# Double-buffering the forward-transpose PSUM area and moving the residual add of the first GNN combine phase from per-group to per-chunk handoffs across PE, DVE and SP

A Trainium2 kernel in raw Bass, reviewed for correctness before it was run.

## The reference

~~~python
import numpy as np
import jax
import jax.numpy as jnp
def _softmax(x, axis=-1):
    return jax.nn.softmax(x, axis=axis)
def _gelu(x):
    return jax.nn.gelu(x, approximate=True)
def _silu(x):
    return jax.nn.silu(x)
def _sigmoid(x):
    return jax.nn.sigmoid(x)
def _layernorm(x, axis=-1, eps=1e-05):
    m = jnp.mean(x, axis=axis, keepdims=True)
    v = jnp.var(x, axis=axis, keepdims=True)
    return (x - m) / jnp.sqrt(v + eps)
def _scatter_add(tgt, idx, src, axis=0):
    return tgt.at[idx].add(src)
def _segment_sum(src, seg, n):
    return jax.ops.segment_sum(src, seg, n)
kernel_name = 'mk_gnn_ffn_d1_gnn_r8_598445'
def setup_inputs(seed: int=0):
    np.random.seed(seed)
    _w = jnp.asarray
    def _rec_inputs():
        import jax
        import jax.numpy as jnp
        _gk = jax.random.key(seed)
        x = -0.0002117 + 1 * jax.random.normal(jax.random.fold_in(_gk, 1), (6250, 256), jnp.float32)
        _s = jax.random.randint(jax.random.fold_in(_gk, 2), (50000,), 0, 6250, jnp.int32)
        _d = jax.random.randint(jax.random.fold_in(_gk, 3), (50000,), 0, 6250, jnp.int32)
        _loop = jnp.arange(6250, dtype=jnp.int32)
        src = jnp.concatenate([_s, _d, _loop])
        dst = jnp.concatenate([_d, _s, _loop])
        _o = jnp.argsort(dst, stable=True)
        src = src[_o]
        dst = dst[_o]
        return (x, src, dst)
    x, src, dst = _rec_inputs()
    def _L0_gnn_setup():
        import jax, jax.numpy as jnp
        import numpy as np
        N_NODES = 12500
        CHANNELS = 256
        REDUCTION = 4
        K = 2
        N_EDGES = 400000
        def _gcn_conv(x, edge_index, W, b):
            N = x.shape[0]
            loop = jnp.arange(N, dtype=edge_index.dtype)
            src = jnp.concatenate([edge_index[0], loop])
            dst = jnp.concatenate([edge_index[1], loop])
            deg = jax.ops.segment_sum(jnp.ones_like(dst, dtype=x.dtype), dst, num_segments=N)
            dis = jnp.where(deg > 0, jax.lax.rsqrt(deg), 0.0)
            norm = dis[src] * dis[dst]
            h = x @ W
            agg = jax.ops.segment_sum(h[src] * norm[:, None], dst, num_segments=N)
            return agg + b
        key = jax.random.key(seed)
        k1, k2, k3, k4 = jax.random.split(key, 4)
        hid = CHANNELS // REDUCTION
        x = jax.random.normal(k1, (N_NODES, CHANNELS), dtype=jnp.float32)
        edge_index = jax.random.randint(k2, (2, N_EDGES), 0, N_NODES, dtype=jnp.int64)
        W1 = jax.random.normal(k3, (CHANNELS, hid), dtype=jnp.float32) / np.sqrt(CHANNELS)
        b1 = jnp.zeros((hid,), dtype=jnp.float32)
        W2 = jax.random.normal(k4, (hid, 2 * K * CHANNELS), dtype=jnp.float32) / np.sqrt(hid)
        b2 = jnp.zeros((2 * K * CHANNELS,), dtype=jnp.float32)
        return {'x': x, 'edge_index': edge_index, 'W1': W1, 'b1': b1, 'W2': W2, 'b2': b2}
    _L0_gnn_all = _L0_gnn_setup()
    _L0_gnn_in = {k: v for k, v in _L0_gnn_all.items() if k in ('W1', 'b1', 'W2', 'b2')}
    del _L0_gnn_all
    def _L0_ffn_setup():
        import jax, jax.numpy as jnp
        import numpy as np
        B, S, H, F, E, K = (8, 512, 256, 512, 16, 2)
        EPS = 1e-05
        key = jax.random.key(seed)
        ks = jax.random.split(key, 9)
        sc = 0.02
        return {'x': jax.random.normal(ks[0], (B, S, H), dtype=jnp.float32), 'gate_w': jax.random.normal(ks[1], (H, E), dtype=jnp.float32) * sc, 'gate_b': jnp.zeros((E,), dtype=jnp.float32), 'w1': jax.random.normal(ks[2], (E, H, F), dtype=jnp.float32) * sc, 'b1': jnp.zeros((E, F), dtype=jnp.float32), 'w2': jax.random.normal(ks[3], (E, F, H), dtype=jnp.float32) * sc, 'b2': jnp.zeros((E, H), dtype=jnp.float32), 'gamma': jnp.ones((H,), dtype=jnp.float32), 'beta': jnp.zeros((H,), dtype=jnp.float32)}
    _L0_ffn_all = _L0_ffn_setup()
    _L0_ffn_in = {k: v for k, v in _L0_ffn_all.items() if k in ('gate_w', 'gate_b', 'w1', 'b1', 'w2', 'b2', 'gamma', 'beta')}
    del _L0_ffn_all
    return {'x': x, 'src': src, 'dst': dst, 'L0_gnn_W1': _L0_gnn_in['W1'], 'L0_gnn_b1': _L0_gnn_in['b1'], 'L0_gnn_W2': _L0_gnn_in['W2'], 'L0_gnn_b2': _L0_gnn_in['b2'], 'L0_ffn_gate_w': _L0_ffn_in['gate_w'], 'L0_ffn_gate_b': _L0_ffn_in['gate_b'], 'L0_ffn_w1': _L0_ffn_in['w1'], 'L0_ffn_b1': _L0_ffn_in['b1'], 'L0_ffn_w2': _L0_ffn_in['w2'], 'L0_ffn_b2': _L0_ffn_in['b2'], 'L0_ffn_gamma': _L0_ffn_in['gamma'], 'L0_ffn_beta': _L0_ffn_in['beta']}
def reference(x, src, dst, L0_gnn_W1, L0_gnn_b1, L0_gnn_W2, L0_gnn_b2, L0_ffn_gate_w, L0_ffn_gate_b, L0_ffn_w1, L0_ffn_b1, L0_ffn_w2, L0_ffn_b2, L0_ffn_gamma, L0_ffn_beta):
    import jax
    import jax.numpy as jnp
    def _L0_gnn_ref(x, edge_index, W1, b1, W2, b2):
        import jax, jax.numpy as jnp
        import numpy as np
        N_NODES = 12500
        CHANNELS = 256
        REDUCTION = 4
        K = 2
        N_EDGES = 400000
        def _gcn_conv(x, edge_index, W, b):
            N = x.shape[0]
            loop = jnp.arange(N, dtype=edge_index.dtype)
            src = jnp.concatenate([edge_index[0], loop])
            dst = jnp.concatenate([edge_index[1], loop])
            deg = jax.ops.segment_sum(jnp.ones_like(dst, dtype=x.dtype), dst, num_segments=N)
            dis = jnp.where(deg > 0, jax.lax.rsqrt(deg), 0.0)
            norm = dis[src] * dis[dst]
            h = x @ W
            agg = jax.ops.segment_sum(h[src] * norm[:, None], dst, num_segments=N)
            return agg + b
        k = K
        C = x.shape[1]
        theta = _gcn_conv(x, edge_index, W1, b1)
        theta = jax.nn.relu(jnp.mean(theta, axis=0))
        theta = theta @ W2 + b2
        theta = 2.0 * jax.nn.sigmoid(theta) - 1.0
        lambdas = jnp.array([1.0] * k + [0.5] * k, dtype=x.dtype)
        init_v = jnp.array([1.0] + [0.0] * (2 * k - 1), dtype=x.dtype)
        coefs = theta.reshape(C, 2 * k) * lambdas + init_v
        out = x[:, :, None] * coefs[None, :, :k] + coefs[None, :, k:]
        return jnp.max(out, axis=-1)
    def _L0_ffn_ref(x, gate_w, gate_b, w1, b1, w2, b2, gamma, beta):
        import jax, jax.numpy as jnp
        import numpy as np
        B, S, H, F, E, K = (8, 512, 256, 512, 16, 2)
        EPS = 1e-05
        gate_logits = x @ gate_w + gate_b
        topk_vals, topk_idx = jax.lax.top_k(gate_logits, K)
        topk_w = jax.nn.softmax(topk_vals, axis=-1)
        h = jax.nn.relu(jnp.einsum('bsh,ehf->bsef', x, w1) + b1)
        expert_out = jnp.einsum('bsef,efh->bseh', h, w2) + b2
        sel = jnp.take_along_axis(expert_out, topk_idx[:, :, :, None], axis=2)
        moe = jnp.sum(topk_w[..., None] * sel, axis=2)
        y = x + moe
        mu = jnp.mean(y, axis=-1, keepdims=True)
        var = jnp.var(y, axis=-1, keepdims=True)
        return (y - mu) / jnp.sqrt(var + EPS) * gamma + beta
    edge_index = jnp.stack([src, dst])
    x = x + _L0_gnn_ref(_layernorm(x, axis=-1), edge_index, L0_gnn_W1, L0_gnn_b1, L0_gnn_W2, L0_gnn_b2)
    x = x + _L0_ffn_ref(_layernorm(x, axis=-1)[None], L0_ffn_gate_w, L0_ffn_gate_b, L0_ffn_w1, L0_ffn_b1, L0_ffn_w2, L0_ffn_b2, L0_ffn_gamma, L0_ffn_beta)[0]
    return x
_drawn_inputs = setup_inputs
def setup_inputs(seed=0):
    import zlib
    import numpy as np
    out = dict(_drawn_inputs(seed))
    spreads = {'L0_gnn_b1': (0.0, 0.325),
     'L0_gnn_b2': (0.0, 0.1),
     'L0_ffn_gate_b': (0.0, 0.297),
     'L0_ffn_b1': (0.0, 0.8),
     'L0_ffn_b2': (0.0, 0.279),
     'L0_ffn_gamma': (1.0, 0.2),
     'L0_ffn_beta': (0.0, 0.1)}
    factors = {'L0_gnn_W1': 8.0}
    for name, (base, spread) in spreads.items():
        noise = np.random.default_rng([zlib.crc32(name.encode()), seed]).standard_normal(out[name].shape)
        drawn = base * np.exp(spread * noise) if base else spread * noise
        out[name] = jnp.asarray(drawn.astype(out[name].dtype))
    for name, factor in factors.items():
        out[name] = (out[name] * factor).astype(out[name].dtype)
    return out
~~~

## The kernel before

This version passed the check below.

Parts that the change does not touch are left out, as marked.

~~~python
import concourse.bass as bass
from concourse import mybir
from contextlib import ExitStack
P = 128
N, C = 6250, 256
EDGES = 106250
HID = 64
E, F = 16, 512
NT = -(-N // P)
LAST = N - (NT - 1) * P
EPS = 1e-5
EC = EDGES // P
ETAIL = EDGES - EC * P
GC = 32
NCH = 832
NG = NCH // GC
LO_BITS = 7
PAD_SRC = 8191
LOD, KA, KB = 98, 8, 8
HD = KA * KB
KT = LOD + KA + KB
DIV_MUL, DIV_SHIFT = 10700, 20
PAD_DST = LOD * (HD + 4)
LAG = 8
BLK = -(-NCH // P)
GT = 7
NGT = NT // GT
# ... lines 28 to 31 left out
NDG = len(DG)
# ... lines 33 to 44 left out
NFG, FT = len(FG), max(n for _, n in FG)
YBUFS, SBUFS = 4, 3
CAP = 6400
MT = (2 * N + E * (P - 1)) // P
XROWS = E * CAP
WCOLS = 2 * C * F // P
W2COLS = C * F // P
W1BUFS = 4
XW = C + 5
XBUFS, OBUFS = 4, 3
XNBUFS = 3
X_AT = E * WCOLS * 4 - 2 * GT * C * 4
TRASH = 2 * NT * P
# ... lines 58 to 60 left out
def build(nc, x, src, dst, gW1, gb1, gW2, gb2, gate_w, gate_b, w1, b1, w2, b2, gamma, beta, out):
    fp32, bf16, fp16 = mybir.dt.float32, mybir.dt.bfloat16, mybir.dt.float16
    i32, u32 = mybir.dt.int32, mybir.dt.uint32
    ALU = mybir.AluOpType
    ACT = mybir.ActivationFunctionType
    AX = mybir.AxisListType
    ds = bass.ds
    ctx = ExitStack()
    with ctx:
        def sb(name, shape, dt):
            return ctx.enter_context(nc.sbuf_tensor(name, shape, dt))
        def sem(name):
            return ctx.enter_context(nc.semaphore(name))
        key_rows = nc.dram_tensor("key_rows", (3, NCH, P), fp16, kind="Internal").ap()
        dis_lin = nc.dram_tensor("dis_lin", (NT * P,), fp32, kind="Internal").ap()
        xs = nc.dram_tensor("xs", (XROWS + P, XW), fp32, kind="Internal").ap()
        ys = nc.dram_tensor("ys", (TRASH + MT * P, C), fp32, kind="Internal").ap()
        W = sb("W", [P, E * WCOLS], fp32)
        XH = sb("XH", [P, NT, C], fp32)
        RB = 14336
        R = sb("R", [P, RB // 4], fp32)
# ... lines 82 to 101 left out
        EARLY = 4
# ... lines 103 to 149 left out
        D_AT = E * W2COLS * 4 + W1BUFS * 2 * F * 4
# ... lines 151 to 233 left out
        SLOT = sb("SLOT", [P, NT, 2], fp32)
# ... lines 235 to 254 left out
        PS = ctx.enter_context(nc.psum_tensor("PS", [P, 8, 512], fp32))
# ... lines 256 to 261 left out
        def linker(eng, signal, start=0):
            state = [start, 0]
            def link(ins):
                state[1] += 1
                ins.then_inc(signal, 1)
                eng.wait_ge(signal, state[0] + state[1])
            def rebase(base):
# ... lines 269 to 343 left out
        B_DEG, B_ACC, B_G, B_ROWS, B_DIS, B_R = 0, 0, 1, 2, 3, 4
        N_CONSTS = 16
        N_TABLES = 3
        NSLOT = 4 * NG
        xin_in = [sem("xin_in0"), sem("xin_in1")]
        turned1 = sem("turned1")
        affined = sem("affined")
        maxed = sem("maxed")
        returned = sem("returned")
        x_added = sem("x_added")
        dve2 = sem("dve2")
        var2 = sem("var2")
# ... lines 356 to 372 left out
        zrows_set = sem("zrows_set")
        rstd2 = sem("rstd2")
        tab_ready = sem("tab_ready")
        tab_turned = sem("tab_turned")
        tables_out = sem("tables_out")
        def x_loads(g):
            return 16 * (g // 2 + 1) + (16 if g == NDG - 1 else 0)
        def sends(g):
            return 16 * 2 * sum(DG[h][1] for h in range(g % XNBUFS, g + 1, XNBUFS))
        def pad_row(eng, e):
            row = eng.value_load(pad_i[0:1, e:e + 1], min_val=0, max_val=XROWS - P)
            eng.dma_start(xs[ds(row, P), :], zrows).then_inc(pads_in, 16)
        TA = PS[:, 0:2, :].rearrange("p b c -> p (b c)").rearrange("p (j k m) -> p j k m", k=2, m=P)
        TB = PS[:, 2:6, :].rearrange("p b c -> p (b c)").rearrange("p (t c) -> p t c", c=C)
        x3_in = [sem(f"x3_in{b}") for b in range(XBUFS)]
        w1_in = [sem(f"w1_in{b}") for b in range(W1BUFS)]
        rows_in = sem("rows_in")
        b2_in = sem("b2_in")
        x_turned = sem("x_turned")
        xt_copied = sem("xt_copied")
        mm1_done = sem("mm1_done")
        relu_act = sem("relu_act")
        relu_dve = sem("relu_dve")
        mm2_done = sem("mm2_done")
        ratio_ready = sem("ratio_ready")
        denom_ready = sem("denom_ready")
# ... lines 399 to 425 left out
        with nc.Block() as block:
            @block.gpsimd
            def _(pool):
                pool.memset(XH[96:P, NT - 1, :], 0.0).then_inc(pads_set, 1)
                pool.wait_ge(pads_set, 1)
                pool.memset(dst_i[:, EC:NCH], PAD_DST).then_inc(pads_set, 1)
# ... lines 432 to 434 left out
                made = [0]
                def const(ins):
                    ins.then_inc(consts_set, 1)
                    made[0] += 1
                const(pool.memset(ident[:, :], 0.0))
                const(pool.memset(identb[:, :], 0.0))
                const(pool.memset(zerob[:, :], 0.0))
                pool.wait_ge(consts_set, made[0])
                for m in (identb, ident):
                    const(pool.affine_select(out=m[:, :], in_=m[:, :], compare_op=ALU.not_equal, fill=1.0,
                                             base=0, pattern=[[-1, P]], channel_multiplier=1))
# ... lines 446 to 497 left out
                nc.gpsimd.memset(zrows[:, C + 4:C + 5], 1.0e6).then_inc(zrows_set, 1)
                for g in range(NDG):
                    t, n = DG[g]
                    pool.wait_ge(slots_ready, g + 1)
                    for j in range(n):
# ... lines 503 to 525 left out
                def add_beta(t):
                    if t == 0:
                        pool.wait_ge(rows_in, 32)
                    nc.gpsimd.tensor_tensor(XH[:, t, :], XH[:, t, :], beta_bc, ALU.add).then_inc(beta_added, 1)
                    pool.wait_ge(beta_added, t + 1)
                def send(t):
# ... lines 532 to 544 left out
            def _(sp):
# ... lines 546 to 550 left out
                for k in range(NGT):
                    full = GT if k < NGT - 1 else GT - 1
                    sp.dma_start(XH[:, k * GT:k * GT + full, :],
                                 x[k * GT * P:(k * GT + full) * P, :].rearrange("(t p) c -> p t c", p=P)
                                 ).then_inc(x_in_sem[k], 16)
                sp.dma_start(XH[0:LAST, NT - 1, :], x[(NT - 1) * P:N, :]).then_inc(x_in_sem[NGT - 1], 16)
                sp.wait_ge(rows_copied, 6)
                for s in range(3):
                    sp.dma_start(key_rows[s, 0:(BLK - 1) * P, :].rearrange("(b q) m -> q b m", q=P),
                                 rowsT[:, s, 0:BLK - 1, :]).then_inc(rows_stored, 16)
                    sp.dma_start(key_rows[s, (BLK - 1) * P:NCH, :],
                                 rowsT[0:NCH - (BLK - 1) * P, s, BLK - 1, :]).then_inc(rows_stored, 16)
                sp.wait_ge(rows_stored, 96)
                def load_keys(g):
                    for s, a, b in ((0, 0, LOD), (1, LOD, LOD + KA), (2, LOD + KA, KT)):
                        sp.dma_start(keys[a:b, g % 2, :],
                                     key_rows[s, g * GC:(g + 1) * GC, :].rearrange("c m -> (c m)")
                                     .partition_broadcast(b - a)).then_inc(key_in[g % 2], 16)
                def load_x(g):
                    t, n = DG[g]
                    full = n if g < NDG - 1 else n - 1
                    if g >= 2:
                        sp.wait_ge(x_added, g - 1)
                    sp.dma_start(x_in[:, g % 2, 0:full, :], x[t * P:(t + full) * P, :].rearrange("(t p) c -> p t c", p=P)
                                 ).then_inc(xin_in[g % 2], 16)
                    if g == NDG - 1:
                        sp.dma_start(x_in[0:LAST, g % 2, n - 1, :], x[(NT - 1) * P:N, :]).then_inc(xin_in[g % 2], 16)
                load_keys(0)
                load_keys(1)
                for e in range(EARLY_W2):
                    load_expert(sp, e, weights_in)
                sp.wait_ge(gW2_turned, 1)
                for g in range(2, NG):
                    sp.wait_ge(oht_ready, g - 1)
                    load_keys(g)
# ... lines 586 to 588 left out
                for e in range(EARLY_W2, E):
                    load_expert(sp, e, weights_in)
                for g in range(2, NDG):
                    load_x(g)
                    if g == 2:
# ... lines 594 to 609 left out
                for b in range(XNBUFS):
                    sp.wait_ge(xn_sent[b], sends(max(g for g in range(NDG) if g % XNBUFS == b)))
                sp.wait_ge(pads_in, 16 * (E + 1))
                for t in range(XBUFS):
# ... lines 614 to 655 left out
            def _(act):
# ... lines 657 to 675 left out
                summed, meaned, passed = {}, {}, []
                def step(ins):
                    ins.then_inc(ln_step, 1)
                    steps[0] += 1
                def junk_row():
# ... lines 681 to 684 left out
                def sums(k):
                    act.wait_ge(x_in_sem[k], 16 if k < NGT - 1 else 32)
                    for t in range(k * GT, (k + 1) * GT):
                        out_row = junk_row()
                        step(act.activation(out_row, XH[:, t, :], ACT.Copy, accum_out=lnsum[:, t:t + 1]))
                    summed[k] = steps[0]
                def means(k):
# ... lines 692 to 695 left out
                def squares(k):
                    act.wait_ge(ln_step, meaned[k])
                    for t in range(k * GT, (k + 1) * GT):
                        out_row = junk_row()
                        step(act.activation(out_row, XH[:, t, :], ACT.Square, bias=nmean[:, t:t + 1],
                                            accum_out=lnsq[:, t:t + 1]))
                for k in range(NGT):
# ... lines 703 to 725 left out
                for n in range(NSLOT):
# ... lines 727 to 738 left out
                    while normalised < NT and normalised * (NSLOT - 8) < (n - 3) * NT:
                        t = normalised
                        act.activation(XH[:, t, :], XH[:, t, :], ACT.Identity, bias=nmr[:, t:t + 1],
                                       scale=rstd[:, t:t + 1]).then_inc(xhat_ready, 1)
                        normalised += 1
# ... lines 744 to 750 left out
                act.wait_ge(small_in, 80)
                act.activation(th[:, :], PS[0:HID, 3, 0:1], ACT.Relu, bias=gb1_col[:, :],
                               scale=1.0 / N).then_inc(th_ready, 1)
                act.wait_ge(z_ready, 1)
                act.activation(zcol[:, :, :], zcol[:, :, :], ACT.Sigmoid).then_inc(sig_ready, 1)
                def affine(q):
                    g, j0, n = CH[q]
                    act.wait_ge(turned1, q + 1)
                    if q >= 2:
                        act.wait_ge(returned, q - 1)
                    for k in range(2):
                        for into, s, c in ((bra, 0, 2), (brb, 1, 3)):
                            last = act.activation(into[q % 2][:, k, 0:n, :], TA[:, 0:n, k, :], ACT.Identity,
                                                  bias=coef[:, k, c:c + 1], scale=coef[:, k, s:s + 1])
                    last.then_inc(affined, 1)
                def root2(g):
                    t, n = DG[g]
                    act.wait_ge(var2, g + 1)
                    act.activation(sd[:, t:t + n], tmpa[:, t:t + n], ACT.Sqrt).then_inc(sd2, 1)
                def normalise(g):
                    t, n = DG[g]
                    act.wait_ge(norm2, g + 1)
                    if g >= XNBUFS:
                        act.wait_ge(xn_sent[g % XNBUFS], sends(g - XNBUFS))
                    act.activation(xn[:, g % XNBUFS, 0:n, C + 4], tokc[:, t:t + n], ACT.Copy).then_inc(token_set, 1)
# ... lines 776 to 782 left out
                    for j in range(n):
                        act.activation(xn[:, g % XNBUFS, j, 0:C], XH[:, t + j, :], ACT.Identity, bias=nmr[:, t + j:t + j + 1],
                                       scale=rstd[:, t + j:t + j + 1]).then_inc(xn_ready, 1)
                        if j >= 3 and j % 2 == 1:
# ... lines 787 to 791 left out
                act.activation(warm[:, 1:2], ones1[:, :], ACT.Sqrt).then_inc(warmed, 1)
                for q in GCH[1]:
                    affine(q)
                for g in range(NDG):
                    root2(g)
                    normalise(g)
                    for q in GCH[g + 2] if g + 2 < NDG else ():
                        affine(q)
                act.wait_ge(pads_ready, 1)
# ... lines 801 to 851 left out
                def hat(g):
# ... lines 853 to 856 left out
                    for j in range(FG[g][1]):
                        act.activation(y_hat[u][:, j, :], y_sum(g, j), ACT.Identity, bias=nm4[:, u, j:j + 1],
                                       scale=rs4[:, u, j:j + 1]).then_inc(hat_ready, 1)
                root(0)
                for g in range(NFG):
                    hat(g)
                    if g + 1 < NFG:
                        root(g + 1)
            @block.tensor
            def _(pe):
                def turn1(q):
                    g, j0, n = CH[q]
                    if q >= 1:
                        pe.wait_ge(affined, q)
                    for j in range(n):
                        for k in range(2):
                            last = nc.tensor.transpose(TA[:, j, k, :], XH[:, DG[g][0] + j0 + j, k * P:(k + 1) * P], ident[:, :])
                    last.then_inc(turned1, 1)
                pe.wait_ge(consts_set, N_CONSTS)
                pe.wait_ge(dst_split, 4)
                for s, values in enumerate((dlo, da, db)):
                    turned = PS[:, B_ROWS + s, :].bitcast(bf16).rearrange("p (b m) -> p b m", m=P)
                    for b in range(BLK):
                        cols = min(P, NCH - b * P)
                        last = nc.tensor.transpose(turned[0:cols, b, :], values[:, b * P:b * P + cols], identb[:, :])
                    last.then_inc(rows_turned, 1)
                for g in range(NG):
                    pe.wait_ge(deg_onehots, g + 1)
                    for c in range(GC):
                        last = nc.tensor.matmul(PS[0:HD, B_DEG, 0:LOD], oh_hi[g % 2][:, c // 2, :, c % 2],
                                                oh_lo[g % 2][:, c // 2, 0:LOD, c % 2],
                                                start=(g == 0 and c == 0), stop=(g == NG - 1 and c == GC - 1))
                    last.then_inc(deg_free, 1)
                pe.wait_ge(deg_copied, 1)
                nc.tensor.transpose(PS[0:LOD, B_G, 0:HD], degT[0:HD, :], ident[0:HD, 0:HD]).then_inc(deg_turned, 1)
                pe.wait_ge(dis_ready, 1)
                nc.tensor.transpose(PS[0:HD, B_DIS, 0:LOD], disA[0:LOD, :], ident[0:LOD, 0:LOD]).then_inc(dis_turned, 1)
                pe.wait_ge(table_ready, 1)
                pe.wait_ge(tables_set, N_TABLES)
                def rows_of(n):
# ... lines 897 to 901 left out
                    for h in range(2):
                        at = (8 * i + 4 * h) * P
                        last = nc.tensor.matmul(PS[0:2 * HD, B_R + 2 * (n % 2) + h, :], table[0:KT, :],
                                                oh_t[0:KT, g % 2, at:at + 4 * P], start=True, stop=True)
                    last.then_inc(rows_out, 1)
                def values_of(n):
# ... lines 908 to 911 left out
                    for c in range(8):
                        at = 2 * (8 * i + c)
                        last = nc.tensor.matmul(PS[:, B_G + g % 2, at:at + 2], masked[0:2 * HD, n % 3, c * P:(c + 1) * P],
                                                sel[0:2 * HD, :], start=True, stop=True)
                    last.then_inc(masked_free, 1)
                def scatter(n):
# ... lines 918 to 920 left out
                    for c in range(8 * i, 8 * i + 8):
                        last = nc.tensor.matmul(PS[0:2 * NT, B_ACC, 0:P],
                                                weighted[g % 2][:, c // 2, :, c % 2],
                                                oh_lo[g % 2][:, c // 2, :, c % 2],
# ... lines 925 to 928 left out
                for n in range(NSLOT):
# ... lines 930 to 934 left out
                    if n == NSLOT - 12:
                        pe.wait_ge(dis_in, 16)
                        pe.wait_ge(dis_copied, 1)
                        nc.tensor.transpose(PS[:, B_DIS, LOD:LOD + NT], disR[0:NT, :], ident[0:NT, 0:NT]).then_inc(dis_back, 1)
                values_of(NSLOT - 1)
                for n in range(NSLOT - LAG, NSLOT):
                    last = scatter(n)
                pe.wait_ge(scattered, NG)
                pe.sem_inc(acc_done, 1)
                nc.tensor.transpose(PS[:, 7, 0:E * 4], b1_rows[:, :], ident[0:E * 4, 0:E * 4]).then_inc(b1_turned, 1)
                nc.tensor.matmul(PS[:, 4, 0:C], zerob[:, :], zerob[:, :].unsqueeze(1).to_broadcast([P, 2, P]),
                                 start=True, stop=False)
                pe.wait_ge(acc_copied, 1)
                nc.tensor.matmul(PS[:, 1, 0:NT], acc_sb[0:2 * NT, :], comb[0:2 * NT, :], start=True, stop=True
                                 ).then_inc(acc_turned, 1)
                pe.wait_ge(node_w, 1)
                pe.wait_ge(xhat_ready, NT)
                for t in range(NT):
                    q = 32 * (t % 4)
                    last = nc.tensor.matmul(PS[q:q + 1, 4, 0:C], wts[:, t:t + 1], XH[:, t, :], start=False, stop=False)
                nc.tensor.matmul(PS[:, 4, 0:C], zerob[:, :], zerob[:, :].unsqueeze(1).to_broadcast([P, 2, P]), start=False,
                                 stop=True).then_inc(v_done, 1)
                turn1(0)
                pe.wait_ge(v_rows_copied, 1)
                for k in range(2):
                    last = nc.tensor.matmul(PS[:, 2, k:k + 1], vrows[:, k * P:(k + 1) * P], ones1[:, :],
                                            start=True, stop=True)
                last.then_inc(v_turned, 1)
                pe.wait_ge(small_in, 80)
                pe.wait_ge(v_copied, 1)
                for k in range(2):
                    last = nc.tensor.matmul(PS[0:HID, 3, 0:1], gW1_sb[:, k, :], vcol[:, k:k + 1],
                                            start=(k == 0), stop=(k == 1))
                last.then_inc(th_done, 1)
                pe.wait_ge(gW2_turned, 1)
                pe.wait_ge(th_ready, 1)
                for k in range(2):
                    for j in range(4):
                        at = (4 * k + j) * P
                        last = nc.tensor.matmul(PS[:, 3, 8 + 4 * k + j:9 + 4 * k + j], gW2_sb[:, at:at + P], th[:, :],
                                                start=True, stop=True)
                last.then_inc(z_done, 1)
                def back(q):
                    g, j0, n = CH[q]
                    pe.wait_ge(maxed, q + 1)
                    if g >= 1:
                        pe.wait_ge(x_added, g)
                    for j in range(n):
                        for k in range(2):
                            last = nc.tensor.transpose(TB[:, j0 + j, k * P:(k + 1) * P], bra[q % 2][:, k, j, :], ident[:, :])
                    last.then_inc(returned, 1)
                def turn2(g, b0=0, b1=4):
                    t, n = DG[g]
                    for b in range(b0, min(b1, -(-n // 2))):
                        m = min(2, n - 2 * b)
                        pe.wait_ge(xn_ready, t + 2 * b + m)
                        if T2[g] + b >= 1:
                            pe.wait_ge(turned2_read, T2[g] + b)
                        for j in range(m):
                            for k in range(2):
                                last = nc.tensor.transpose(PS[:, 6, j * C + k * P:j * C + (k + 1) * P],
                                                           xn[:, g % XNBUFS, 2 * b + j, k * P:(k + 1) * P], ident[:, :])
                        last.then_inc(turned2, 1)
                def gate(g, j0=0, j1=GT):
                    t, n = DG[g]
                    pe.wait_ge(turned2_read, T2[g + 1])
                    if g >= 1:
                        pe.wait_ge(logits_read, g)
                        pe.wait_ge(prefix_read, g)
                    for j in range(j0, min(j1, n)):
                        for k in range(2):
                            last = nc.tensor.matmul(PS[:, 7, j * E:(j + 1) * E], xnT[:, j, k, :], gw_sb[:, k, :],
                                                    start=(k == 0), stop=(k == 1))
                    if j1 >= n:
                        last.then_inc(logits_done, 1)
                def prefix(g):
                    t, n = DG[g]
                    pe.wait_ge(counted, g + 1)
                    s = cnt_in[:, GT - n:GT + 1, :].rearrange("p j e -> p (j e)")
                    nc.tensor.matmul(PS[:, 7, P:P + (n + 1) * E], upper[:, :], s, start=True, stop=False)
                    for j in range(n):
                        o = PS[:, 7, P + (j + 1) * E:P + (n + 1) * E].rearrange("p (j e) -> p j e", e=E)
                        last = nc.tensor.matmul(o, onesb[:, :], cnt_in[:, GT - n + j:GT - n + j + 1, :].to_broadcast([P, n - j, E]),
                                                start=False, stop=(j == n - 1))
                    last.then_inc(prefixed, 1)
                turn1(GCH[1][0])
                back(0)
                turn1(GCH[1][1])
                for q in GCH[1]:
                    back(q)
                turn2(0)
                turn1(GCH[2][0])
                gate(0)
                turn1(GCH[2][1])
                prefix(0)
                for q in GCH[2]:
                    back(q)
                turn2(1)
                turn1(GCH[3][0])
                gate(1, 0, 3)
                turn1(GCH[3][1])
                gate(1, 3, GT)
                for g in range(2, NDG):
                    if g + 1 < NDG:
                        for q in GCH[g + 1]:
                            back(q)
                    if g + 2 < NDG:
                        turn1(GCH[g + 2][0])
                    turn2(g, 0, 2)
                    prefix(g - 1)
                    turn2(g, 2, 4)
                    gate(g, 0, 4)
                    if g + 2 < NDG:
                        turn1(GCH[g + 2][1])
                    gate(g, 4, GT)
                prefix(NDG - 1)
                pe.wait_ge(tab_ready, 1)
                nc.tensor.transpose(PS[0:1, 6, 0:P], et[:, 0:1], ident[:, :])
                nc.tensor.transpose(PS[0:1, 6, P:2 * P], et[:, 1:2], ident[:, :])
                nc.tensor.matmul(PS[:, 6, 2 * P:3 * P], onesb[:, :], et_diag[:, :], start=True, stop=True).then_inc(tab_turned, 1)
                pe.wait_ge(tables_out, 3)
                def turn_x(t):
# ... lines 1057 to 1061 left out
                    for k in range(2):
                        last = nc.tensor.transpose(PS[:, u, k * P:(k + 1) * P], cols[:, k, :], ident[:, :])
                    last.then_inc(x_turned, 1)
                def up(t):
# ... lines 1066 to 1071 left out
                    for j in range(4):
                        for k in range(2):
                            last = nc.tensor.matmul(PS[:, 2 + 2 * u + j // 2, (j % 2) * P:(j % 2 + 1) * P], W1S[:, b, k, j * P:(j + 1) * P],
                                                    XT3[:, u, k, :], start=(k == 0), stop=(k == 1))
                    last.then_inc(mm1_done, 1)
                def down(t, e):
# ... lines 1078 to 1082 left out
                    for j in range(4):
                        last = nc.tensor.matmul(PS[:, 6 + u, 0:C], HT3[:, u, j, :], wt2(e * W2COLS, j),
                                                start=(j == 0), stop=(j == 3))
                    last.then_inc(mm2_done, 1)
# ... lines 1087 to 1099 left out
                for g in range(NFG):
# ... lines 1101 to 1104 left out
                    for j in range(n):
                        for k in range(2):
                            last = nc.tensor.matmul(y_sum(g, j), ident[:, :], y_two[g % YBUFS][:, j, k, :],
                                                    start=(k == 0), stop=(k == 1))
                        last.then_inc(y_summed, 1)
            @block.vector
            def _(dve):
# ... lines 1112 to 1123 left out
                dve.wait_ge(dst_split, 2)
                def onehot(into, part, g, size):
                    pairs_of = part[:, g * GC:(g + 1) * GC].rearrange("p (c r) -> p c r", r=2).unsqueeze(2)
                    return nc.vector.tensor_tensor(into, pairs_of.to_broadcast([P, GC // 2, size, 2]),
                                                   iota2[:, 0:size, :].unsqueeze(1).to_broadcast([P, GC // 2, size, 2]),
                                                   ALU.is_equal)
# ... lines 1130 to 1200 left out
                nc.vector.tensor_tensor(zcol[:, :, :], PS[:, 3, 8:16].rearrange("p (k j) -> p k j", j=4), gb2_col[:, :, :], ALU.add
                                        ).then_inc(z_ready, 1)
                dve.wait_ge(sig_ready, 1)
                link(nc.vector.tensor_scalar(coef[:, :, :], zcol[:, :, :], 2.0, -1.0, ALU.mult, ALU.add))
                link(nc.vector.tensor_scalar(coef[:, :, 0:1], coef[:, :, 0:1], 1.0, 1.0, ALU.mult, ALU.add))
                nc.vector.tensor_scalar(coef[:, :, 2:4], coef[:, :, 2:4], 0.5, None, ALU.mult).then_inc(coef_ready, 1)
                link = linker(dve, dve2)
                def widest(q):
                    g, j0, n = CH[q]
                    dve.wait_ge(affined, q + 1)
                    nc.vector.tensor_tensor(bra[q % 2][:, :, 0:n, :], bra[q % 2][:, :, 0:n, :], brb[q % 2][:, :, 0:n, :], ALU.max
                                            ).then_inc(maxed, 1)
                def add_x(g):
                    t, n = DG[g]
                    dve.wait_ge(returned, GCH[g][-1] + 1)
                    dve.wait_ge(xin_in[g % 2], x_loads(g))
                    nc.vector.tensor_tensor(XH[:, t:t + n, :], TB[:, 0:n, :], x_in[:, g % 2, 0:n, :], ALU.add).then_inc(x_added, 1)
                    dve.wait_ge(x_added, g + 1)
                    for j in range(n):
                        ins = nc.vector.bn_stats(st2[:, j, :], XH[:, t + j, :])
                    link(ins)
                    for j in range(n):
                        ins = nc.vector.bn_aggr(mv2[:, j, :], st2[:, j, :])
                    link(ins)
                    nc.vector.tensor_scalar(tmpa[:, t:t + n], mv2[:, 0:n, 1], EPS, None, ALU.add).then_inc(var2, 1)
                def scale(g):
                    t, n = DG[g]
                    dve.wait_ge(sd2, g + 1)
                    nc.vector.reciprocal(rstd[:, t:t + n], sd[:, t:t + n]).then_inc(rstd2, 1)
                    dve.wait_ge(rstd2, g + 1)
                    nc.vector.scalar_tensor_tensor(nmr[:, t:t + n], mv2[:, 0:n, 0], -1.0, rstd[:, t:t + n], ALU.mult, ALU.mult
                                                   ).then_inc(norm2, 1)
                def route(g):
                    t, n = DG[g]
                    u = g % XNBUFS
                    dve.wait_ge(logits_done, g + 1)
# ... lines 1237 to 1239 left out
                    for j in range(n):
                        ins = nc.vector.max(top[:, j, :], logit[:, j, :])
                    link(ins)
                    if g >= XNBUFS:
                        dve.wait_ge(xn_sent[u], sends(g - XNBUFS))
                    nc.vector.tensor_scalar(xn[:, u, 0:n, C:C + 2], top[:, 0:n, 0:2], 1.0, None, ALU.mult).then_inc(logits_sent, 1)
                    for j in range(n):
                        ins = nc.vector.max_index(topi[:, j, :], top[:, j, :], logit[:, j, :])
                    link(ins)
                    link(nc.vector.tensor_scalar(xn[:, u, 0:n, C + 2:C + 4], topi[:, 0:n, 0:2], 1.0, None, ALU.mult))
                    for k in range(2):
                        link(nc.vector.tensor_tensor(
                            oh[:, k, 0:n], iota16[:, :].unsqueeze(1).to_broadcast([P, n, E]),
                            xn[:, u, 0:n, C + 2 + k:C + 3 + k].to_broadcast([P, n, E]), ALU.is_equal))
                    if g == NDG - 1:
                        for k in range(2):
                            nc.vector.tensor_scalar(oh[:, k, n - 1, :], oh[:, k, n - 1, :], rowmask[:, :], None,
# ... lines 1257 to 1259 left out
                def place(g):
                    t, n = DG[g]
                    u = g % XNBUFS
                    dve.wait_ge(prefixed, g + 1)
                    link(nc.vector.tensor_tensor(posq[:, 0:n, :], PS[:, 7, P:P + n * E].rearrange("p (j e) -> p j e", e=E),
                                                 carry[:, :].unsqueeze(1).to_broadcast([P, n, E]), ALU.add))
                    link(nc.vector.tensor_tensor(carry[:, :], PS[:, 7, P + n * E:P + (n + 1) * E], carry[:, :], ALU.add))
                    dve.sem_inc(prefix_read, 1)
                    for k in range(2):
                        link(nc.vector.tensor_tensor(prodq[:, 0:n, :], oh[:, k, 0:n], posq[:, 0:n, :], ALU.mult))
                        link(nc.vector.tensor_reduce(SLOT[:, t:t + n, k:k + 1].rearrange("p t o -> p (t o)"),
                                                     prodq[:, 0:n, :], AX.X, ALU.add))
                    nc.vector.tensor_scalar(slot_i[:, u, 0:n], SLOT[:, t:t + n, :], 1.0, None, ALU.mult).then_inc(slots_ready, 1)
                link(nc.vector.tensor_copy(carry[:, :], ecap[:, :]))
                widest(0)
                add_x(0)
                widest(GCH[1][0])
                scale(0)
                widest(GCH[1][1])
                add_x(1)
                for q in GCH[2]:
                    widest(q)
                scale(1)
                route(0)
                place(0)
                for g in range(2, NDG):
                    add_x(g)
                    if g + 1 < NDG:
                        for q in GCH[g + 1]:
                            widest(q)
                    scale(g)
                    route(g - 1)
                    place(g - 1)
                route(NDG - 1)
                place(NDG - 1)
                nc.vector.tensor_copy(pad_i[:, :], carry[0:1, :]).then_inc(pads_ready, 1)
                link(nc.vector.tensor_tensor(p16[:, :], carry[:, :], ecap[:, :], ALU.subtract))
                link(nc.vector.tensor_scalar(p16[:, :], p16[:, :], float(P - 1), None, ALU.add))
                link(nc.vector.tensor_copy(cnti[:, :], p16[:, :]))
                link(nc.vector.tensor_scalar(cnti[:, :], cnti[:, :], LO_BITS, None, ALU.logical_shift_right))
                link(nc.vector.tensor_copy(nt16[:, :], cnti[:, :]))
                link(nc.vector.tensor_copy(cum[:, 0, :], nt16[:, :]))
                cur = 0
                for s in (1, 2, 4, 8):
                    link(nc.vector.tensor_copy(cum[:, 1 - cur, 0:s], cum[:, cur, 0:s]))
# ... lines 1305 to 1367 left out
                def stats(g):
                    u, n = g % 2, FG[g][1]
                    for j in range(n):
                        dve.wait_ge(y_summed, FG[g][0] + min(j | 1, n - 1) + 1)
                        ins = nc.vector.bn_stats(st4[:, j, :], y_sum(g, j))
                    ins.then_inc(st4_ready, 1)
                    dve.wait_ge(st4_ready, g + 1)
                    for j in range(n):
                        ins = nc.vector.bn_aggr(mv4[:, u, j, :], st4[:, j, :])
                    ins.then_inc(mv4_ready, 1)
                    dve.wait_ge(mv4_ready, g + 1)
                    nc.vector.tensor_scalar(ve4[:, u, 0:n], mv4[:, u, 0:n, 1], EPS, None, ALU.add).then_inc(var4, 1)
# ... lines 1380 to 1394 left out
                def add_base(g):
                    t, n = FG[g]
                    s = scaled[g % SBUFS]
                    dve.wait_ge(scaled_ready, g + 1)
                    nc.vector.tensor_tensor(s[:, 0:n], s[:, 0:n], XH[:, t:t + n, :], ALU.add).then_inc(out_ready, 1)
                dve.wait_ge(rows_in, 32)
                dve.wait_ge(beta_added, NT)
# ... lines 1402 to 1410 left out
_INS = ['x', 'src', 'dst', 'L0_gnn_W1', 'L0_gnn_b1', 'L0_gnn_W2', 'L0_gnn_b2', 'L0_ffn_gate_w', 'L0_ffn_gate_b',
        'L0_ffn_w1', 'L0_ffn_b1', 'L0_ffn_w2', 'L0_ffn_b2', 'L0_ffn_gamma', 'L0_ffn_beta']
def kernel(**inputs):
# ... lines 1414 to 1419 left out
    for name in _INS:
        a = _np.ascontiguousarray(inputs[name])
        arrays[f"in_{name}"] = a
        args.append(nc.dram_tensor(f"in_{name}", a.shape, _mybir.dt.from_np(a.dtype), kind="ExternalInput").ap())
    args.append(nc.dram_tensor("out_0", (N, C), _mybir.dt.float32, kind="ExternalOutput").ap())
# ... lines 1425 to 1428 left out
~~~

## The change

The change lets the tensor engine transpose the next chunk while the scalar engine still reads the previous one. `TA` becomes two areas of two PSUM banks, picked by `q % 2`, and `TB` shrinks to two banks that hold one chunk. The residual add and its `bn_stats` now run per chunk in `add_x(q)`, while `spread(g)` does the per-group aggregation. `x_added` therefore counts chunks. The PE and DVE programs are reordered so that forward transposes run ahead and back transposes interleave with the routing work.

~~~diff
--- before.py
+++ after.py
@@ -381,10 +381,10 @@
             return 16 * 2 * sum(DG[h][1] for h in range(g % XNBUFS, g + 1, XNBUFS))
         def pad_row(eng, e):
             row = eng.value_load(pad_i[0:1, e:e + 1], min_val=0, max_val=XROWS - P)
             eng.dma_start(xs[ds(row, P), :], zrows).then_inc(pads_in, 16)
-        TA = PS[:, 0:2, :].rearrange("p b c -> p (b c)").rearrange("p (j k m) -> p j k m", k=2, m=P)
-        TB = PS[:, 2:6, :].rearrange("p b c -> p (b c)").rearrange("p (t c) -> p t c", c=C)
+        TA = [PS[:, 2 * u:2 * u + 2, :].rearrange("p b c -> p (b c)").rearrange("p (j k m) -> p j k m", k=2, m=P) for u in range(2)]
+        TB = PS[:, 4:6, :].rearrange("p b c -> p (b c)").rearrange("p (t c) -> p t c", c=C)
         x3_in = [sem(f"x3_in{b}") for b in range(XBUFS)]
         w1_in = [sem(f"w1_in{b}") for b in range(W1BUFS)]
         rows_in = sem("rows_in")
         b2_in = sem("b2_in")
@@ -569,9 +569,9 @@
                 def load_x(g):
                     t, n = DG[g]
                     full = n if g < NDG - 1 else n - 1
                     if g >= 2:
-                        sp.wait_ge(x_added, g - 1)
+                        sp.wait_ge(x_added, GCH[g - 2][-1] + 1)
                     sp.dma_start(x_in[:, g % 2, 0:full, :], x[t * P:(t + full) * P, :].rearrange("(t p) c -> p t c", p=P)
                                  ).then_inc(xin_in[g % 2], 16)
                     if g == NDG - 1:
                         sp.dma_start(x_in[0:LAST, g % 2, n - 1, :], x[(NT - 1) * P:N, :]).then_inc(xin_in[g % 2], 16)
@@ -759,9 +759,9 @@
                     if q >= 2:
                         act.wait_ge(returned, q - 1)
                     for k in range(2):
                         for into, s, c in ((bra, 0, 2), (brb, 1, 3)):
-                            last = act.activation(into[q % 2][:, k, 0:n, :], TA[:, 0:n, k, :], ACT.Identity,
+                            last = act.activation(into[q % 2][:, k, 0:n, :], TA[q % 2][:, 0:n, k, :], ACT.Identity,
                                                   bias=coef[:, k, c:c + 1], scale=coef[:, k, s:s + 1])
                     last.then_inc(affined, 1)
                 def root2(g):
                     t, n = DG[g]
@@ -865,13 +865,13 @@
             @block.tensor
             def _(pe):
                 def turn1(q):
                     g, j0, n = CH[q]
-                    if q >= 1:
-                        pe.wait_ge(affined, q)
+                    if q >= 2:
+                        pe.wait_ge(affined, q - 1)
                     for j in range(n):
                         for k in range(2):
-                            last = nc.tensor.transpose(TA[:, j, k, :], XH[:, DG[g][0] + j0 + j, k * P:(k + 1) * P], ident[:, :])
+                            last = nc.tensor.transpose(TA[q % 2][:, j, k, :], XH[:, DG[g][0] + j0 + j, k * P:(k + 1) * P], ident[:, :])
                     last.then_inc(turned1, 1)
                 pe.wait_ge(consts_set, N_CONSTS)
                 pe.wait_ge(dst_split, 4)
                 for s, values in enumerate((dlo, da, db)):
@@ -973,16 +973,17 @@
                         at = (4 * k + j) * P
                         last = nc.tensor.matmul(PS[:, 3, 8 + 4 * k + j:9 + 4 * k + j], gW2_sb[:, at:at + P], th[:, :],
                                                 start=True, stop=True)
                 last.then_inc(z_done, 1)
+                turn1(1)
                 def back(q):
                     g, j0, n = CH[q]
                     pe.wait_ge(maxed, q + 1)
-                    if g >= 1:
-                        pe.wait_ge(x_added, g)
+                    if q >= 1:
+                        pe.wait_ge(x_added, q)
                     for j in range(n):
                         for k in range(2):
-                            last = nc.tensor.transpose(TB[:, j0 + j, k * P:(k + 1) * P], bra[q % 2][:, k, j, :], ident[:, :])
+                            last = nc.tensor.transpose(TB[:, j, k * P:(k + 1) * P], bra[q % 2][:, k, j, :], ident[:, :])
                     last.then_inc(returned, 1)
                 def turn2(g, b0=0, b1=4):
                     t, n = DG[g]
                     for b in range(b0, min(b1, -(-n // 2))):
@@ -1016,29 +1017,27 @@
                         o = PS[:, 7, P + (j + 1) * E:P + (n + 1) * E].rearrange("p (j e) -> p j e", e=E)
                         last = nc.tensor.matmul(o, onesb[:, :], cnt_in[:, GT - n + j:GT - n + j + 1, :].to_broadcast([P, n - j, E]),
                                                 start=False, stop=(j == n - 1))
                     last.then_inc(prefixed, 1)
-                turn1(GCH[1][0])
                 back(0)
                 turn1(GCH[1][1])
-                for q in GCH[1]:
-                    back(q)
+                back(GCH[1][0])
+                turn1(GCH[2][0])
                 turn2(0)
-                turn1(GCH[2][0])
+                back(GCH[1][1])
                 gate(0)
                 turn1(GCH[2][1])
                 prefix(0)
-                for q in GCH[2]:
-                    back(q)
+                back(GCH[2][0])
                 turn2(1)
                 turn1(GCH[3][0])
                 gate(1, 0, 3)
                 turn1(GCH[3][1])
                 gate(1, 3, GT)
                 for g in range(2, NDG):
+                    back(GCH[g][1])
                     if g + 1 < NDG:
-                        for q in GCH[g + 1]:
-                            back(q)
+                        back(GCH[g + 1][0])
                     if g + 2 < NDG:
                         turn1(GCH[g + 2][0])
                     turn2(g, 0, 2)
                     prefix(g - 1)
@@ -1209,17 +1208,21 @@
                     g, j0, n = CH[q]
                     dve.wait_ge(affined, q + 1)
                     nc.vector.tensor_tensor(bra[q % 2][:, :, 0:n, :], bra[q % 2][:, :, 0:n, :], brb[q % 2][:, :, 0:n, :], ALU.max
                                             ).then_inc(maxed, 1)
-                def add_x(g):
+                def add_x(q):
+                    g, j0, n = CH[q]
+                    t = DG[g][0] + j0
+                    dve.wait_ge(returned, q + 1)
+                    if j0 == 0:
+                        dve.wait_ge(xin_in[g % 2], x_loads(g))
+                    nc.vector.tensor_tensor(XH[:, t:t + n, :], TB[:, 0:n, :], x_in[:, g % 2, j0:j0 + n, :], ALU.add).then_inc(x_added, 1)
+                    dve.wait_ge(x_added, q + 1)
+                    for j in range(n):
+                        ins = nc.vector.bn_stats(st2[:, j0 + j, :], XH[:, t + j, :])
+                    link(ins)
+                def spread(g):
                     t, n = DG[g]
-                    dve.wait_ge(returned, GCH[g][-1] + 1)
-                    dve.wait_ge(xin_in[g % 2], x_loads(g))
-                    nc.vector.tensor_tensor(XH[:, t:t + n, :], TB[:, 0:n, :], x_in[:, g % 2, 0:n, :], ALU.add).then_inc(x_added, 1)
-                    dve.wait_ge(x_added, g + 1)
-                    for j in range(n):
-                        ins = nc.vector.bn_stats(st2[:, j, :], XH[:, t + j, :])
-                    link(ins)
                     for j in range(n):
                         ins = nc.vector.bn_aggr(mv2[:, j, :], st2[:, j, :])
                     link(ins)
                     nc.vector.tensor_scalar(tmpa[:, t:t + n], mv2[:, 0:n, 1], EPS, None, ALU.add).then_inc(var2, 1)
@@ -1272,24 +1275,30 @@
                     nc.vector.tensor_scalar(slot_i[:, u, 0:n], SLOT[:, t:t + n, :], 1.0, None, ALU.mult).then_inc(slots_ready, 1)
                 link(nc.vector.tensor_copy(carry[:, :], ecap[:, :]))
                 widest(0)
                 add_x(0)
+                spread(0)
                 widest(GCH[1][0])
                 scale(0)
+                add_x(GCH[1][0])
                 widest(GCH[1][1])
-                add_x(1)
-                for q in GCH[2]:
-                    widest(q)
+                add_x(GCH[1][1])
+                spread(1)
+                widest(GCH[2][0])
                 scale(1)
                 route(0)
+                widest(GCH[2][1])
                 place(0)
                 for g in range(2, NDG):
-                    add_x(g)
+                    for q in GCH[g]:
+                        add_x(q)
+                    spread(g)
                     if g + 1 < NDG:
-                        for q in GCH[g + 1]:
-                            widest(q)
+                        widest(GCH[g + 1][0])
                     scale(g)
                     route(g - 1)
+                    if g + 1 < NDG:
+                        widest(GCH[g + 1][1])
                     place(g - 1)
                 route(NDG - 1)
                 place(NDG - 1)
                 nc.vector.tensor_copy(pad_i[:, :], carry[0:1, :]).then_inc(pads_ready, 1)
~~~

## The check

The check is the build for the chip, then a run in the instruction-level simulator with its race detector on. The run must end, and the outputs must be finite and agree with the reference within bounds. The ways it can end:

A. it passes
B. a data race: two accesses to the same memory (SBUF, PSUM or DRAM) that nothing orders, a PSUM bank conflict among them
C. a semaphore race: a wait that different increments can meet, or an increment or clear that is not ordered with a wait and can change what the wait sees
D. deadlock or hang: instructions wait on each other for ever, whether the build finds the cycle, the simulator stops, or the run times out
E. NaN or inf turns up in an output or on the way
F. wrong values: finite, but they differ from the reference by more than the check allows
G. a read of memory that was never written or still holds another tile's data, or an access out of bounds
H. the build refuses the kernel: no space, an operand or instruction that the hardware rules do not allow, or a check of the builder such as low-precision accumulation
I. the chip stops the program with an error

## The review, before the run

`CH`, `GCH` and `DG` are not shown. The old calls imply `GCH[0] = [0]` and two chunks in every later group, so `GCH[g] = [2g-1, 2g]`. A chunk holds at most four tiles.

**PSUM map, the riskiest part.** `TA[0]` is banks 0-1, `TA[1]` is banks 2-3 and `TB` is banks 4-5. Banks 2 and 3 also serve the coefficient chain just before this phase:
- Bank 2 holds the turned v. PE waits on `v_copied` before going on, so this is safe.
- Bank 3 column 0 holds theta. PE waits on `th_ready`, so this is safe.
- Bank 3 columns 8-15 hold z. PE writes them and signals `z_done`. DVE then reads `PS[:, 3, 8:16]` in the `zcol` add and signals `z_ready`.

**Least trusted place: the new `turn1(1)` directly after `last.then_inc(z_done, 1)`.** Its only guard is now `if q >= 2: pe.wait_ge(affined, q - 1)`, so q = 1 waits for nothing. It writes `TA[1][:, j, k, :]`. Tiles j = 0 and 1 fill bank 2. Tile j = 2, k = 0 covers bank 3 columns 0-127 on all partitions, which includes the z columns 8-15.

PE has no wait on `z_ready`, `sig_ready` or `coef_ready` between the z matmuls and these transposes. The DVE read is ordered after `z_done`, but nothing orders it before the transposes. The same bytes are read by DVE and overwritten by PE with no edge between them.

The old code was safe twice over. `TA` stayed in banks 0-1, and `turn1(GCH[1][0])` waited for `affined >= 1`. `affine(0)` needs `coef`, which is made from z. `back(0)`, the first old writer of bank 3, waited for `maxed`, which has the same ancestry.

The hazard needs chunk 1 to hold at least three tiles. `gate(1, 0, 3)` followed by `gate(1, 3, GT)` means group 1 has at least four tiles. Later groups of up to seven split the gate at 4, so a split at 3 suggests five or six tiles and a first chunk of three. Only a two-tile first chunk would stay inside bank 2.

The Trainium skill's PSUM page adds that PE writes and VectorE reads in one bank and quadrant collide even on disjoint columns. Here the columns overlap as well.

**Other buffers.**
- `TA` reuse: `turn1(q)` waits for `affine(q-2)`, the last reader of that half. Safe for q >= 2.
- `TB` reuse: `back(q)` waits `x_added >= q`, so `add_x(q-1)` has finished reading. Bank 4's earlier v rows are closed by `v_rows_copied`. Safe.
- `bra`/`brb`: `affine(q)` waits `returned >= q-1`, which means `back(q-2)` is done, and `widest(q-2)` came before that. Safe.
- `x_in`: `load_x(g)` now waits `GCH[g-2][-1] + 1`, which is every add of group g-2. The second chunk inherits the first chunk's `xin_in` wait on the same engine. Safe.
- `st2`: each chunk links its last `bn_stats`, and `spread` links its last `bn_aggr` before `st2` is written again. Safe.

**Counts and progress.** Each chunk gives one increment of `turned1`, `affined`, `maxed`, `returned` and `x_added`. PE issues back 0, 1, 2, 3, and then the pair 2g, 2g+1 in each trip, with only 2g in the last. All chunks are covered once and in order.

Tracing g = 2: `back(4)` needs `widest(4)` and `add_x(3)`, and DVE issues both before it waits on `back(4)`. `back(5)` needs `widest(5)`, which follows `add_x(4)` and `spread(2)`. `scale(2)` needs ACT past `affine(6)`, and that needs `turn1(6)` and `back(4)`, both already issued. `prefix(1)` precedes `place(1)`, and `gate(2)` follows it. No cycle appears.

**Shapes and numerics.** `TB[:, 0:n]` with `x_in[:, g % 2, j0:j0 + n]` and `t = DG[g][0] + j0` line up. The arithmetic is unchanged.

Chances: A 9%, B 83%, C 1%, D 2%, E 0.5%, F 2.5%, G 1%, H 0.5%, I 0.5%.

Forecast: B

## The result

The version failed with a data race.

~~~text
PsumBankConflict: PSUM bank conflict (core 0): DVE READ(PS) and the earlier PE WRITE(PS) both use PSUM bank 3, partitions 0-31, and nothing orders them: the earlier instruction is PE instruction #2807 and engine DVE is only synchronized with PE instructions through #2801. Two engines may not access one 2048-byte PSUM bank within the same 32-partition quadrant at the same time, reads included and whether or not their bytes overlap (here partitions 0-127 on PE and 0-127 on DVE): the bank is one single-ported RAM per partition and the hardware does not arbitrate. On trn2 the NEFF runs to completion and NRT reports TRAINIUM_NC_ERROR_TYPE_PSUM_COLLISION (NRT_EXEC_COMPLETED_WITH_ERR, code 1004), a colliding read can return corrupted data and a colliding Activation or DVE write is mostly dropped; measured for every pairing of a PE write, an Activation read or write and a DVE read or write in one block, clean across quadrants and across banks. Order the two with a semaphore wait, or put them on different banks. (neuron-cc's scheduler fences such pairs, in a pass concourse does not run; Tile serializes the accesses to each PSUM bank.)
Prior Instruction I-14047 :  PE Matmult out=[dt.float32@PS_set+1664:[[4096, 128], [1, 128]]] in=[dt.float32@ident_set:[[128, 128], [1, 128]], dt.float32@XH_set+1664:[[12544, 128], [1, 128]]] start_tensor_calc=True stop_tensor_calc=True is_transpose=True tile_size=(128, 128) tile_position=(0, 0)  update:S[turned1]++1
Current Instruction I-21536 : DVE TensorTensor wait:S[z_done]>=1 out=[dt.float32@zcol_set:[[8, 128], [1, 8]]] in=[dt.float32@PS_set+1544:[[4096, 128], [1, 8]], dt.float32@gb2_col_set:[[8, 128], [1, 8]]] op=AluOpType.add  update:S[z_ready]++1
~~~

## The repair

A later version passed the same check. Against the failing version:

~~~diff
--- before.py
+++ after.py
@@ -968,18 +968,19 @@
                 last.then_inc(th_done, 1)
                 pe.wait_ge(gW2_turned, 1)
                 pe.wait_ge(th_ready, 1)
                 for k in range(2):
                     for j in range(4):
                         at = (4 * k + j) * P
                         last = nc.tensor.matmul(PS[:, 3, 8 + 4 * k + j:9 + 4 * k + j], gW2_sb[:, at:at + P], th[:, :],
                                                 start=True, stop=True)
                 last.then_inc(z_done, 1)
+                pe.wait_ge(z_ready, 1)
                 turn1(1)
                 def back(q):
                     g, j0, n = CH[q]
                     pe.wait_ge(maxed, q + 1)
                     if q >= 1:
                         pe.wait_ge(x_added, q)
                     for j in range(n):
                         for k in range(2):
                             last = nc.tensor.transpose(TB[:, j, k * P:(k + 1) * P], bra[q % 2][:, k, j, :], ident[:, :])
~~~

## Why

The fault is the pair of new lines that give `TA[1]` banks 2-3 and place `turn1(1)` directly after `last.then_inc(z_done, 1)`. The z matmuls leave their result in `PS[:, 3, 8 + 4 * k + j:9 + 4 * k + j]`, columns 8-15 of bank 3. DVE reads them in the `zcol` add through `PS[:, 3, 8:16]`, after `z_done`, and signals `z_ready`.

Inside `turn1`, the only guard is `if q >= 2: pe.wait_ge(affined, q - 1)`. For q = 1 it does not run. PE therefore goes from the z matmuls into the transposes with no wait between them. The DVE add waits for `z_done`, so it is ordered after the matmuls. Nothing orders it against the transposes, in either direction.

The tool's numbers fit this. A row of `PS` is 4096 floats and a bank is 512.
- The DVE read starts at 1544 = 3·512 + 8, which is bank 3, column 8.
- The PE write starts at 1664 = 3·512 + 128. Counted from the start of `TA[1]` at 1024 it is 640 = 2·256 + 128, so j = 2, k = 1.
- Its input starts at `XH` offset 1664 = 6·256 + 128, so it is tile 6. That transpose carries `turned1`, which marks the last one of its chunk. The chunk has three tiles (4, 5 and 6) and six transposes.
- DVE is synchronized through PE #2801 and the conflicting instruction is #2807. The difference of six matches those six transposes, with the last z matmul as #2801.

The named transpose fills columns 128-255 and so shares only the bank with the read. The one before it, j = 2, k = 0, starts at 1536 and fills columns 0-127 on all partitions, which include z itself. Bank sharing is what the tool objects to. That z can be overwritten before it is read is a second consequence of the same missing edge.

The older version was safe. `TA` lay in banks 0-1, and `turn1(GCH[1][0])` also waited for `affined` to reach 1. The first later writer of bank 3 was `back(0)`, which waits for `maxed`.

The repair is one line, `pe.wait_ge(z_ready, 1)`, before `turn1(1)`. `z_ready` is incremented by the very DVE instruction that reads bank 3, on completion, so every transpose of chunk 1 now follows the read. This protects both the bank and the bytes of z, so it is a cure and not a silencing of the check. It adds no cycle. In PE order `z_done` comes before the new wait, and the `zcol` add that signals `z_ready` waits for `z_done`. `z_ready` reaches 1 and is never lowered in the lines shown, so the existing wait of the scalar engine on it is undisturbed.

The rest of the change is untouched by the repair and passes with it: the smaller `TB`, the per-chunk `x_added`, `spread`, and the new order of the PE and DVE programs.

The evidence does not settle whether z would have come out wrong in the simulator, because the run was stopped at the conflict.

## On a chip

Yes, it could do harm on a chip. By the Trainium skill's PSUM page, a PE write and a VectorE read in one bank and quadrant at once raise `PSUM_COLLISION` and the read can return wrong data. By the code, even without a coincidence in time, the j = 2, k = 0 transpose replaces z if it lands before the `zcol` add reads; which of these happens depends on timing that no run shown measures.

## The review in hindsight

The review was right. The deciding step was to ask, for each bank newly given to `TA`, who had used it last. For bank 3 it followed the z columns to their DVE reader and found that "Its only guard is now `if q >= 2: pe.wait_ge(affined, q - 1)`, so q = 1 waits for nothing." It named the engines, the bank, the columns and the missing `z_ready` edge.

One step rested on inference: "a split at 3 suggests five or six tiles and a first chunk of three", drawn by analogy from the `gate` calls because the chunk table is among the lines left out. The tool message confirms a three-tile chunk: offset 640 within `TA[1]` is j = 2, k = 1, and that transpose carries the `turned1` increment of the chunk's last one.

The review also noted that disjoint columns of one bank collide. That is the form the report took, since the reported transpose covers columns 128-255.

## What to carry to other kernels

When a buffer is doubled into PSUM banks that earlier code used, list every other engine's last access to each new bank, reads and writes alike, and find the wait that puts the first new write after it. A guard of the form `if q >= 2` gives the first use of each half no wait; that use needs an ordering, direct or through earlier waits, after the last use of that bank by each other engine. A signal that the producer has finished does not show that the consumer has read: wait on the reader's semaphore. Count by bank and quadrant and not by column, since the checker and the Trainium skill's PSUM page both treat unordered accesses by two engines to disjoint columns of one bank in one quadrant as a conflict.
